# A change to a kernel

A Trainium2 kernel in raw Bass. Each change is traced through the code before it is run; then its result is given, and at the end why.

## The inputs

From the reference program:

~~~python
kernel_name = 'mk_gps_d1_gnn_r8_b77f11'
~~~

The reference program's inputs, by name, type and shape:

~~~text
x: float32 [1250, 768]
src: int32 [41250]
dst: int32 [41250]
L0_gnn_W1: float32 [768, 2048]
L0_gnn_att_src1: float32 [4, 512]
L0_gnn_att_dst1: float32 [4, 512]
L0_gnn_b1: float32 [2048]
L0_gnn_W2: float32 [2048, 768]
L0_gnn_att_src2: float32 [1, 768]
L0_gnn_att_dst2: float32 [1, 768]
L0_gnn_b2: float32 [768]
L0_mix_qkv_w: float32 [2304, 768]
L0_mix_qkv_b: float32 [2304]
L0_mix_proj_w: float32 [768, 768]
L0_mix_proj_b: float32 [768]
L0_mix_rf: float32 [256, 96]
L0_ffn_Wg: float32 [768, 4]
L0_ffn_bg: float32 [4]
L0_ffn_Wge: float32 [4, 768, 8]
L0_ffn_bge: float32 [4, 8]
L0_ffn_W1: float32 [32, 768, 384]
L0_ffn_b1: float32 [32, 384]
L0_ffn_W2: float32 [32, 384, 768]
L0_ffn_b2: float32 [32, 768]
~~~

## The kernel

This version passes the check below. Parts that the changes do not touch are left out, as marked.

~~~python
from contextlib import ExitStack
import concourse.bass as bass
from concourse import mybir
F32 = mybir.dt.float32
F16 = mybir.dt.float16
BF16 = mybir.dt.bfloat16
I32 = mybir.dt.int32
ALU = mybir.AluOpType
ACT = mybir.ActivationFunctionType
AX = mybir.AxisListType
N = 1250
NT = 10
P = N // NT
D = 768
KD = D // 128
H1 = 4
C1 = 512
F1 = H1 * C1
KF = F1 // 128
# ... lines 20 to 24 left out
RB = 5
EROWS = 324
EG = 3
EGP = EROWS // EG
WIN = 32
NW = 40
SPLIT = 4
SLO = 314
# ... lines 33 to 35 left out
MD = D // MH
RF = 256
NE = 32
NG = 4
EPG = NE // NG
# ... lines 41 to 43 left out
SLOT = 128
# ... lines 45 to 47 left out
XR = 3
# ... lines 49 to 54 left out
        self.eng, self.sem, self.base, self.i, self.per, self.j = eng, sem, 0, 0, 0, 0
# ... lines 56 to 66 left out
class FirstWeights:
    def __init__(self, cx, wide, rest):
        square = lambda a: a.rearrange("p (t d) -> p t d", d=P)
        self.rows = [wide[:, 0:2 * N].rearrange("p (r n) -> p r n", n=N)]
# ... lines 71 to 74 left out
        self.e_ready, self.exp_done, self.w_ready = (cx.sem("gat1_" + s) for s in ("e_ready", "exp_done", "w_ready"))
        self.rows_loaded = [cx.sem(f"gat1_rows_loaded{b}") for b in range(2)]
        self.c_loaded = [cx.sem(f"gat1_c_loaded{b}") for b in range(2)]
class Ctx:
    def __init__(self, nc):
        self.nc, self.sems = nc, []
# ... lines 81 to 86 stand in the diff
        with self.nc.Block(no_gpsimd_drain=True):
            pass
def rows_dma(eng, dst, src, sem):
    eng.dma_start(dst[0:PM], src[0:PM]).then_inc(sem, 16)
    eng.dma_start(dst[PM:P], src[PM:P]).then_inc(sem, 16)
def sb(nc, st, name, shape, dt=F32):
    return st.enter_context(nc.sbuf_tensor(name, shape, dt))
def pb(nc, st, name, shape, dt=F32):
    return st.enter_context(nc.psum_tensor(name, shape, dt))
def refine_rstd(step, dve, rstd, std, veps, tmp):
    step(dve.reciprocal(rstd, std))
    step(dve.tensor_tensor(tmp, rstd, rstd, ALU.mult))
# ... lines 99 to 105 stand in the diff
    stats_done, aggr_done, veps_done, sqrt_done, scale_ready, xn_ready, transposed, used_dve, used_act, id_done = (
# ... lines 107 to 124 stand in the diff
        mv = sb(nc, st, "mv", [P, NT, 2])
        std = sb(nc, st, "std", [P, NT])
# ... lines 127 to 136 left out
        key = sb(nc, st, "edge_key", [EGP, EG, ER])
        slo = sb(nc, st, "edge_slo", [EGP, EG, ER])
        rng = sb(nc, st, "edge_rng", [EGP, 2, EG])
        row = sb(nc, st, "edge_row", [EGP, EG])
        row1 = sb(nc, st, "edge_row1", [EGP, 2, EG])
# ... lines 142 to 149 stand in the diff
        def load_edges(eng, t, v):
            for lo, hi_ in ((0, 96), (96, FULL)):
                eng.dma_start(t[lo:hi_, :, :].rearrange("p g e -> p (g e)"),
                              v[lo * PE_ROWS:hi_ * PE_ROWS].rearrange("(p e) -> p e", e=PE_ROWS)).then_inc(loaded, 16)
            eng.dma_start(t[FULL:FULL + 1, :, :].rearrange("p g e -> p (g e)")[:, 0:REST],
                          v[FULL * PE_ROWS:EDGES].unsqueeze(0)).then_inc(loaded, 16)
# ... lines 156 to 164 left out
        def _(pool):
# ... lines 166 to 170 left out
            pool.memset(ident[:], 0.0).then_inc(id_done, 1)
            pool.wait_ge(id_done, 1)
            pool.affine_select(out=ident[:], in_=ident[:], compare_op=ALU.not_equal, fill=1.0, base=0,
                               pattern=[[-1, 128]], channel_multiplier=1).then_inc(id_done, 1)
            pool.iota(ikey[:], [[1, 128]], base=0, channel_multiplier=0, **kw)
            pool.iota(islo[:], [[1, SLO]], base=0, channel_multiplier=0, **kw)
            pool.iota(off[:], [[WIN * SPLIT, NW]], base=0, channel_multiplier=0, **kw)
            pool.memset(czero[:], 0.0)
            pool.wait_ge(span_ready, 1)
            pool.partition_all_reduce(allb[:], best[:], EGP, bass.bass_isa.ReduceOp.max).then_inc(span_max, 1)
        @block.vector
        def _(dve):
            step = Chain(dve, dve_step)
            dve.wait_ge(loaded, 6 * 16)
            step(dve.tensor_copy(df[:], di[:]))
            step(dve.tensor_copy(sf[:], si[:]))
            step(dve.tensor_scalar(hi[:], sf[:], float(SLO), None, ALU.is_ge))
# ... lines 188 to 232 left out
            for g in range(EG):
                step(dve.tensor_scalar(c1[:], win[:], float(WIN - 1), rng[:, 0, g:g + 1], ALU.add, ALU.is_ge))
                step(dve.scalar_tensor_tensor(c1[:], win[:], rng[:, 1, g:g + 1], c1[:], ALU.is_le, ALU.mult))
                for e in range(2):
                    ins = dve.scalar_tensor_tensor(best[:, e, :], c1[:], row1[:, e, g:g + 1], best[:, e, :],
# ... lines 238 to 244 left out
            dve.memset(keyT[:, EROWS:EROWS + 2 * RB], -1.0)
            dve.memset(sloT[:, EROWS:EROWS + 2 * RB], 0.0)
            for j, dest in enumerate((keyT, sloT)):
                dve.wait_ge(turned, j + 1)
# ... lines 249 to 266 stand in the diff
            act.wait_ge(blank, 2)
            load_edges(act, si, src)
            for t in range(1, NT, 2):
                rows_dma(act, xa[:, t, :], x[t * P:(t + 1) * P, :], x_loaded[t])
# ... lines 271 to 312 left out
def numerator(nc, cx, tag, half, rfT, qT, kv, attn, load_next):
    HH, A, HT = MH // 2, MD + 1, NT // 2
    feat, exped, num, num_used = (cx.sem(tag + s) for s in ("feat", "exped", "num", "num_used"))
    dve_step = cx.sem(tag + "num_step")
    with ExitStack() as st:
# ... lines 318 to 359 left out
        def _(dve):
            step = Chain(dve, dve_step)
            dve.sem_inc(num_used, 2)
            with dve.Fori(0, HH // 2) as i:
                step.start(i, 8)
                for b in range(2):
                    for j in range(2):
# ... lines 367 to 369 left out
                        step(dve.reciprocal(den[:, j, :], den[:, j, :]))
                        dve.tensor_tensor(attn[:, j * HT:(j + 1) * HT, bass.ds((i * 2 + b) * MD + half * HH * MD, MD)],
# ... lines 372 to 384 stand in the diff
        junk = sb(nc, st, "proj_junk", [128, 2, D])
# ... lines 386 to 391 left out
        def _(sp):
# ... lines 393 to 396 left out
            for t in range(NT):
                b = t % XR
                if t < KF // KC:
                    sp.dma_start(w2s[:, t * KC:(t + 1) * KC, :],
                                 W2[t * KC * 128:(t + 1) * KC * 128, :].rearrange("(k p) n -> p k n", p=128)
                                 ).then_inc(w2_loaded[t], 16)
                sp.wait_ge(summed, 2 * t + 2)
                rows_dma(sp, x1_dram[t * P:(t + 1) * P, :], xr[:, b, :], stores[b])
# ... lines 405 to 412 stand in the diff
                b = t % 2
# ... lines 414 to 418 left out
                last.then_inc(turned, 1)
# ... lines 420 to 445 left out
        def _(dve):
# ... lines 447 to 460 left out
            def attention_columns(k):
# ... lines 462 to 465 left out
                for side in range(2):
# ... lines 467 to 469 left out
                    dve.tensor_tensor_reduce(out=junk[:, side, :], in0=w2s[:, k, :], in1=a2[:, side, :], scale=1.0,
                                             scalar=0.0, op0=ALU.mult, op1=ALU.add,
                                             accum_out=wa2[:, k, side:side + 1]).then_inc(wa2_step, 1)
            turn(0)
            turn(1)
            dve.wait_ge(loaded, 32)
            dve.tensor_tensor(bias[:, 0, :], bias[:, 0, :], bias[:, 1, :], ALU.add).then_inc(biased, 1)
            dve.wait_ge(biased, 1)
            for t in range(NT):
# ... lines 479 to 486 stand in the diff
    for c in range(3):
        cols = slice(c * D + half * HW, c * D + (half + 1) * HW)
# ... lines 489 to 495 stand in the diff
    SCALE = MD ** -0.5
    RING = 4
# ... lines 498 to 509 stand in the diff
    KH = KD // 2
    slice_loaded = [cx.sem(tag + f"slice_loaded{k}") for k in range(KD // 2)]
    with ExitStack() as st:
        qT = sb(nc, st, tag + "qT", [A, HH, N])
        kv = sb(nc, st, tag + "kv", [128, HH, 2, A])
        with ExitStack() as st1:
# ... lines 516 to 521 left out
            vs = sb(nc, st1, tag + "vs", [P, HH, A])
            kT = sb(nc, st1, tag + "kT", [A, HH, P])
            phik = sb(nc, st1, tag + "phik", [P, HH, RF])
            zero = sb(nc, st1, tag + "zero", [P, 128])
# ... lines 526 to 531 left out
            KV = [pb(nc, st1, tag + f"KV{j}", [128, 2, 2, A]) for j in range(2)]
# ... lines 533 to 554 left out
            def _(pool):
                pool.memset(zero[:], 0.0).then_inc(consts, 1)
                pool.memset(vs[:], 1.0).then_inc(consts, 1)
            @block.vector
            def _(dve):
                step = Chain(dve, dve_step)
                dve.wait_ge(b_loaded, 48 * (half + 1))
                if half == 0:
# ... lines 563 to 568 stand in the diff
                    def window(i):
                        win = half * PER * NT + i
                        second, end = span(dve, win)
                        def rows(r):
# ... lines 573 to 603 left out
                    for t in range(NT):
# ... lines 605 to 611 left out
                        for c, (done, turned, evac, squared, ready) in enumerate(pair):
                            dve.wait_ge(squared, t + 1)
                            step(dve.tensor_reduce(nrm[:, c, :], sq[:, c, :, :], AX.X, ALU.add))
                            dve.tensor_scalar(qs[:, c, :, MD:A], nrm[:, c, :].unsqueeze(2), -0.5, None, ALU.mult
# ... lines 616 to 622 stand in the diff
                                          ).then_inc(v_evac, 1)
# ... lines 624 to 626 left out
                dve.wait_ge(kv_step, NT)
                for j in range(2):
                    dve.tensor_copy(kv[:, 2 * j:2 * j + 2, :, :], KV[j][:]).then_inc(kv_copied, 1)
# ... lines 630 to 657 left out
            def _(pe):
# ... lines 659 to 677 left out
                def features(t, j):
# ... lines 679 to 681 left out
                    for h in range(2):
                        last = pe.matmul(PH[:, h, :], kT[:, 2 * j + h, :], rfT[:], start=True, stop=True,
                                         skip_group_check=True)
                    last.then_inc(phi, 1)
                def keys_values(t, stop):
                    pe.wait_ge(exped, 2 * t + 2)
                    pe.wait_ge(v_evac, t + 1)
                    for h in range(HH):
                        for m in range(2):
# ... lines 691 to 700 stand in the diff
                        def rows(fresh):
# ... lines 702 to 713 left out
                        with pe.Fori(second, end, RB) as _:
                            rows(False)
                        pe.matmul(S[:, 0:16], czero[:], islo[:, 0:16], start=False, stop=True, skip_group_check=True
                                  ).then_inc(counted, 1)
# ... lines 718 to 723 stand in the diff
                        if more:
                            gemm(0, t + 1, q_done, q_evac)
                        window(PER * t, *span(pe, half * PER * NT + PER * t))
# ... lines 727 to 730 left out
                        window(PER * t + 1, *span(pe, half * PER * NT + PER * t + 1))
                        features(t, 1)
                        if more:
                            gemm(2, t + 1, v_done, v_evac)
# ... lines 735 to 741 stand in the diff
    MASK0, MAX_PER, MAX_PAIR, MT_PAIR = 1, 3, 16, 17
    J = 2 * H1
# ... lines 744 to 751 left out
    rows_loaded, looped, masked, maxed, turned, copied, m_ready, m_turned, m_copied, m_stored, consts = (
        cx.sem("mask_" + s) for s in ("rows_loaded", "looped", "masked", "maxed", "turned", "copied", "m_ready",
                                      "m_turned", "m_copied", "m_stored", "consts"))
    w_loaded = [cx.sem(f"first_w_loaded{b}") for b in range(2)]
# ... lines 756 to 759 left out
    with ExitStack() as st:
        wide, rest = space
# ... lines 762 to 771 left out
        rows = h[H1 - 1][:].rearrange("p t c -> p (t c)")[:, 0:H1 * N].rearrange("p (h n) -> p h n", n=N)
# ... lines 773 to 780 left out
        B = lambda hd, i, j: w[hd % 2][:, i * HK:(i + 1) * HK, j * HC:(j + 1) * HC]
# ... lines 782 to 785 left out
        def _(sp):
# ... lines 787 to 795 left out
            load_w(1)
# ... lines 797 to 802 stand in the diff
                sp.wait_ge(turned, 3 * (t - 1))
# ... lines 804 to 839 left out
        def _(dve):
# ... lines 841 to 846 left out
            def weight_sum(hd, i):
                W = WT[hd % 2]
# ... lines 849 to 862 left out
            def largest(i):
                t, hd = i // H1, i % H1
                if hd == 0:
                    if 1 <= t < NT - 1:
                        loop(t + 1)
                    dve.wait_ge(masked, t + 1)
                if i == 0:
                    dve.wait_ge(rows_loaded, 64)
                else:
                    dve.wait_ge(maxed, i)
                dve.tensor_tensor_reduce(out=junk[:], in0=rows[0:P, hd, :], in1=mk[t % 2], scale=1.0,
                                         scalar=-3.0e38, op0=ALU.subtract, op1=ALU.max,
                                         accum_out=big[:, t, hd:hd + 1]).then_inc(maxed, 1)
            def some_largest(n, part):
                first = MAX_PER * (n - MASK0)
# ... lines 878 to 894 left out
            dve.tensor_tensor(S3, xnT[:, 0:HK, 0:TOK], S3, ALU.subtract).then_inc(s_ready, 1)
            dve.wait_ge(s_ready, 2)
# ... lines 897 to 905 stand in the diff
                                  ALU.subtract).then_inc(gat.e_ready, 1)
            def weights(t):
                dve.wait_ge(gat.exp_done, t + 1)
                dve.wait_ge(gat.c_loaded[t], 32)
                dve.tensor_tensor(gat.wt[t], gat.e[t], gat.cnt[t], ALU.mult).then_inc(gat.w_ready, 1)
            for n in range(PAIRS):
                hd, i = n // HT, n % HT
                tile_of(n, c11, p2_done, 0, 0, Y2)
# ... lines 914 to 922 stand in the diff
                if n == PAIRS - 2:
                    for b in range(2):
# ... lines 925 to 938 stand in the diff
                    dve.wait_ge(maxed, H1 * NT)
                    dve.wait_ge(al_kept, 1)
                    step(dve.tensor_tensor(big[:], big[:], al[:, :, H1:2 * H1], ALU.add))
# ... lines 942 to 948 left out
        def _(act):
# ... lines 950 to 974 left out
            for n in range(PAIRS):
# ... lines 976 to 983 left out
                for t in range(NT):
# ... lines 985 to 993 stand in the diff
                for k in range(HK):
                    last = pe.matmul(bank[:, 0:HC], stationary(k), moving[:, k, :], start=fresh and k == 0,
                                     stop=k == HK - 1, skip_group_check=True)
                last.then_inc(done, 1)
            def first(n):
# ... lines 999 to 1062 left out
            for n in range(PAIRS):
# ... lines 1064 to 1075 left out
                if n == MAX_PAIR:
                    pe.wait_ge(copied, NT)
                    pe.wait_ge(m_ready, 1)
                    for j in range(3):
                        for t in range(width[j]):
# ... lines 1081 to 1093 stand in the diff
        brow = sb(nc, st, "gat1_brow", [128, F1])
        rows = [gat.rows[0], sb(nc, st, "gat1_rows1", [128, 2, N])[:]]
# ... lines 1096 to 1128 left out
        def _(pool):
            pool.memset(w2[:, :, D + 2:D + 4], 0.0).then_inc(ext_ready, 1)
            pool.tensor_copy(w2[:, :, D // 2:D // 2 + 2], wa2[:]).then_inc(ext_ready, 1)
        @block.vector
# ... lines 1133 to 1138 stand in the diff
                if t == 0:
                    dve.wait_ge(rows_loaded[hb], (hd - hb) * 16 + 32)
                dve.wait_ge(e_ready, g)
                step(dve.tensor_tensor(u, al[:, :, bass.ds(hd, 1)].to_broadcast([P, NT, P]),
                                       rows[hb][0:P, 0:1, t * P:(t + 1) * P].to_broadcast([P, NT, P]), ALU.add))
                step(dve.scalar_tensor_tensor(u, u, SLOPE, u, ALU.mult, ALU.max))
                dve.wait_ge(w_ready, g - 1)
                dve.tensor_tensor(e[b], u, rows[hb][0:P, 1:2, t * P:(t + 1) * P].to_broadcast([P, NT, P]),
                                  ALU.subtract).then_inc(e_ready, 1)
            def weights(hd, t):
                b, g = t % 2, hd * NT + t
                dve.wait_ge(exp_done, g + 1)
                dve.wait_ge(c_loaded[b], hd * (2 * HT16) + 32 * (t // 2 + 1))
                dve.wait_ge(agg, g + 1)
                dve.tensor_tensor(wt[b], e[b], cnt[b], ALU.mult).then_inc(w_ready, 1)
# ... lines 1154 to 1170 left out
            def body(hd, hb, first, last):
                for t in range(NT):
                    if t + 2 < NT:
# ... lines 1174 to 1179 stand in the diff
                    elif not last:
                        weights(hd + 1, t + 2 - NT)
# ... lines 1182 to 1184 left out
        def _(act):
            act.sem_inc(t_evac, 2)
# ... lines 1187 to 1192 stand in the diff
                        exp_scores(hd, t + 2)
                    elif not last:
                        exp_scores(hd + 1, t + 2 - NT)
                    b = t % 2
                    act.wait_ge(mn_ready, hd * NT + (t + 3))
                    act.activation(mn[b][:], mn[b][:], ACT.Exp).then_inc(exp_mn, 1)
                    act.wait_ge(turned, hd * NT + (t + 3))
                    if not (first and t < 2):
                        act.wait_ge(stored[b], hd * HT16 + 16 * (t // 2))
                    act.activation(oT[b][:], T[b][:], ACT.Copy).then_inc(t_evac, 1)
                    act.wait_ge(t_evac, hd * NT + (t + 3))
# ... lines 1204 to 1211 stand in the diff
            pe.sem_inc(turned, 2)
            def aggregate(hd, t):
                b, g = t % 2, hd * NT + t
                pe.wait_ge(w_ready, g + 1)
# ... lines 1216 to 1238 left out
def load_second_weights(eng, c, W2, w, w_loaded):
    KC, HW = 4, D // 2
    for j in range(2):
        eng.dma_start(w[:, c * KC:(c + 1) * KC, j * (HW + 2):j * (HW + 2) + HW],
                      W2[c * KC * 128:(c + 1) * KC * 128, j * HW:(j + 1) * HW].rearrange("(k p) n -> p k n", p=128)
# ... lines 1244 to 1250 stand in the diff
    in_loaded = [first_loaded, cx.sem("gat2p_in1")]
    s_loaded = [cx.sem(f"gat2p_s{k}") for k in range(4)]
# ... lines 1253 to 1259 left out
    turned, copied, stored = (cx.sem("gat2p_" + s) for s in ("turned", "copied", "stored"))
# ... lines 1261 to 1264 left out
    with ExitStack() as st:
# ... lines 1266 to 1271 left out
        S = flat[:, 2 * KH * W:2 * KH * W + PART]
# ... lines 1273 to 1280 left out
        B = lambda i, j: w[:, i * KH:(i + 1) * KH, j * W:(j + 1) * W]
        A = lambda n, i, j: pair[n % 2][:, i, j * PART:(j + 1) * PART]
# ... lines 1283 to 1285 left out
        block = st.enter_context(nc.Block(no_gpsimd_drain=True))
        @block.sync
# ... lines 1288 to 1293 stand in the diff
            def load_sums(n):
                sp.wait_ge(s1_kept, 16 * (n + 1))
# ... lines 1296 to 1328 left out
        def _(dve):
# ... lines 1330 to 1350 left out
            def largest(t):
                if t >= 1:
                    dve.wait_ge(maxed, t)
                dve.tensor_tensor_reduce(out=junk[:], in0=row[0:P, :], in1=mask[:, t, :], scale=1.0, scalar=-3.0e38,
                                         op0=ALU.subtract, op1=ALU.max, accum_out=big[:, t:t + 1]).then_inc(maxed, 1)
# ... lines 1356 to 1374 left out
            def c12_of(n):
                tile_of(n, c12, p3_done, 0, 1, X[n % 2], C(n, 0, 1), 0)
            c22_of(0)
            for j in range(3):
                dve.wait_ge(turned, j + 1)
# ... lines 1380 to 1390 stand in the diff
                largest(t)
            c12_of(1)
            for t in (6, 7):
                largest(t)
# ... lines 1395 to 1515 left out
        self.eng, self.sem, self.n = eng, sem, 0
# ... lines 1517 to 1522 left out
def gat2_route_phase(nc, cx, al2, rows_m, u, e0, wt0, cnt0, e_ready, exp_done, w_ready, c_loaded, c_dram, h2, x1, x_loaded, rows_t, rows_loaded, wg, wge, bg, bge, xn2_dram,
                     out, ident, b2s, b2_loaded, b2_dram, comb, cT, codes, posm, etab, offs, total, ntile, tstart,
                     load_experts, out_stored, spare):
    BATCHES = ((0, 4), (4, 7), (7, 10))
    EARLY = 5
    UNITS = [((0, 1), 0), ((0, 1), 1), ((2, 3), 0), ((2, 3), 1), ((4, 5), 0), ((4, 5), 1), ((6,), 0), ((6,), 1)]
    L = NG + NE
    TG = NT * NG
# ... lines 1531 to 1533 left out
    (stats_done, sqrt_done, scale_ready, xn_ready, turned, t_evac, w_loaded, lg_done, lg_added, zeroed, zstored) = (
        cx.sem("rn_" + s) for s in
        ("stats_done", "sqrt_done", "scale_ready", "xn_ready", "turned", "t_evac", "w_loaded", "lg_done", "lg_added",
         "zeroed", "zstored"))
    xn_stored = [cx.sem(f"rn_stored{b}") for b in range(2)]
    (consts, exp_in, exp_out, cum_ready, counted, comb_ready, y_done, y_added, pre, cmp_zero) = (
        cx.sem("rt_" + s) for s in
        ("consts", "exp_in", "exp_out", "cum_ready", "counted", "comb_ready", "y_done", "y_added", "pre", "cmp_zero"))
# ... lines 1542 to 1557 left out
        zero = sb(nc, st, "rn_zero", [SLOT, 384])
# ... lines 1559 to 1575 left out
        rest = sb(nc, st, "rt_rest", [P, TG, EPG])
# ... lines 1577 to 1661 left out
            def step(ins):
                steps.after(steps.put(ins))
            def scores(t):
                b = t % 2
                dve.wait_ge(e_ready, t)
                step(dve.tensor_tensor(u, al2[:, :, 0:1].to_broadcast([P, NT, P]),
                                       rows_t[0:P, t * P:(t + 1) * P].unsqueeze(1).to_broadcast([P, NT, P]), ALU.add))
                step(dve.scalar_tensor_tensor(u, u, SLOPE, u, ALU.mult, ALU.max))
                if t >= 2:
                    dve.wait_ge(w_ready, t - 1)
                dve.tensor_tensor(e[b], u, rows_m[0:P, t * P:(t + 1) * P].unsqueeze(1).to_broadcast([P, NT, P]),
                                  ALU.subtract).then_inc(e_ready, 1)
            def weights(t):
                b = t % 2
                dve.wait_ge(exp_done, t + 1)
                dve.wait_ge(c_loaded[b], 32 * (t // 2 + 1))
                if t >= 2:
                    dve.wait_ge(agg, t - 1)
                dve.tensor_tensor(wt[b], e[b], cnt[b], ALU.mult).then_inc(w_ready, 1)
# ... lines 1681 to 1700 left out
            def logits(t):
                if t == 0:
                    dve.wait_ge(w_loaded, 64)
                dve.wait_ge(lg_done, t + 1)
                dve.tensor_tensor(gl[:, t, :], LG[:, 0:NG], brow[0:P, 0:NG], ALU.add)
                dve.tensor_tensor(el[:, t * NG:(t + 1) * NG, :].rearrange("p g e -> p (g e)"), LG[:, NG:L],
                                  brow[0:P, NG:L], ALU.add).then_inc(lg_added, 1)
# ... lines 1708 to 1854 left out
            def exp_scores(t):
                act.wait_ge(e_ready, t + 1)
                act.activation(e[t % 2], e[t % 2], ACT.Exp).then_inc(exp_done, 1)
# ... lines 1858 to 1928 left out
            def logits(t):
                pe.wait_ge(t_evac, use_of(t) + 1)
                if t == 0:
                    pe.wait_ge(w_loaded, 64)
                if t >= 1:
                    pe.wait_ge(lg_added, t)
                given[0] += 1
                for k in range(KD):
                    last = pe.matmul(LG, xT[t % 2][:, k, :], w[:, k, :], start=(k == 0),
                                     stop=(k == KD - 1))
                last.then_inc(lg_done, 1)
# ... lines 1940 to 2009 left out
    w1, w2 = weights
    eng.dma_start(w1[b], W1[e, :, :, :].rearrange("o p k n -> p (o k) n")).then_inc(w_loaded[b], 16)
    eng.dma_start(w2[b], W2[e, :, :, :].rearrange("o p k n -> p (o k) n")).then_inc(w_loaded[b], 16)
def expert_phase(nc, cx, W1, W2, weights, early, b1T, w_loaded, b1_loaded, xn2_dram, out, out_stored, x1, comb, cT, b2s,
# ... lines 2014 to 2022 left out
    LATE = 7
    UNITS = [((7, 8), 0), ((7, 8), 1), ((9,), 0), ((9,), 1)]
    w1, w2 = weights
# ... lines 2026 to 2267 left out
def build(nc, ins, out):
    x = ins["x"]
    dram = lambda name, *shape: nc.dram_tensor(name, shape, F32).ap()
    with ExitStack() as st:
        cx = Ctx(nc)
        x1_dram = dram("x1_dram", N, D)
        alT_dram = dram("alT_dram", 2 * H1, N)
        mT_dram = dram("mT_dram", H1, N)
        al2T_dram = dram("al2T_dram", 2, N)
        m2T_dram = dram("m2T_dram", 1, N)
        ct_dram = dram("ct_dram", NW * 128, SLO)
# ... lines 2279 to 2282 left out
        ident = sb(nc, st, "ident", [128, 128])
        wa2 = sb(nc, st, "gnn_wa2", [128, KF, 2])
        wa = sb(nc, st, "gnn_wa", [128, KD, 2 * H1])
        with ExitStack() as st1:
            st_x = ExitStack()
            xnT = st_x.enter_context(nc.sbuf_tensor("xnT", [128, KD, N], F32, side="right"))
            with ExitStack() as st2:
# ... lines 2290 to 2295 stand in the diff
                rfT = sb(nc, st2, "mix_rfT", [MD + 1, RF])
                xr = sb(nc, st2, "proj_x", [P, XR, D])
                xr_loaded = [cx.sem(f"proj_x_loaded{b}") for b in range(XR)]
                counting = (sb(nc, st2, "count_ikey", [128, 128]), sb(nc, st2, "count_islo", [128, SLO], F16),
                            sb(nc, st2, "count_off", [128, NW]), sb(nc, st2, "count_zero", [128, 128], BF16))
                w_proj = w_qkv[:, :, 0:2, :].rearrange("p k c n -> p k (c n)")
                rf_loaded, proj_loaded, mix_b_loaded = (
                    cx.sem(s) for s in ("mix_rf_loaded", "proj_w_loaded", "mix_b_loaded"))
                mix_loaded = [cx.sem(f"mix_w_loaded{c}") for c in range(3)]
                def load_half(half):
                    return lambda eng: load_mix_weights(eng, half, ins["L0_mix_qkv_w"], ins["L0_mix_qkv_b"], w_qkv,
                                                        b_qkv, mix_loaded, mix_b_loaded)
                def load_proj(eng):
                    eng.dma_start(w_proj, ins["L0_mix_proj_w"].rearrange("(k p) n -> p k n", p=128)
                                  ).then_inc(proj_loaded, 16)
# ... lines 2311 to 2324 stand in the diff
            wide, rest = sb(nc, st1, "first_wide", [128, 5 * N]), sb(nc, st1, "first_rest", [128, KD * C1 * 7 // 4])
# ... lines 2326 to 2340 stand in the diff
        codes = sb(nc, st, "codes", [P, NT, NE, 6], BF16)
        posm = sb(nc, st, "posm", [P, NT, NE])
        etab = sb(nc, st, "etab", [1, NTAB], I32)
# ... lines 2344 to 2363 left out
        with ExitStack() as st1:
# ... lines 2365 to 2368 left out
            rows_m = scratch[:, 0:N]
            u, e0, wt0, cnt0 = (scratch[0:P, i * N:(i + 1) * N].rearrange("p (t d) -> p t d", d=P) for i in range(1, 5))
            rows_loaded = cx.sem("gat2_rows_loaded")
            m_loaded, e_ready, exp_done, w_ready = (
                cx.sem("gat2_" + s) for s in ("m_loaded", "e_ready", "exp_done", "w_ready"))
            c_loaded = [cx.sem(f"gat2_c_loaded{b}") for b in range(2)]
# ... lines 2375 to 2381 stand in the diff
                             load_experts, out_stored, h0[:, 0:2 * KF * P])
        for b in range(EARLY, NB):
# ... lines 2384 to 2388 left out
def kernel(**inputs):
# ... lines 2390 to 2393 left out
    ins = {k: nc.dram_tensor(f"in_{k}", a.shape, mybir.dt.from_np(a.dtype), kind="ExternalInput").ap()
# ... lines 2395 to 2399 left out
~~~

## The check

Each version is built for the chip and then run in the instruction-level simulator with its race detector on. The run must end, and the outputs must be finite and agree with the reference within bounds. A version can fail by a data race, a semaphore race, a deadlock, NaN or inf, wrong values, a read of memory that it has not written, or a refusal by the build. The simulator fills memory that was never written with NaN and refuses most reads of bytes that still belong to an earlier tile.

## Change 1, to the kernel above

~~~diff
--- before.py
+++ after.py
@@ -81,6 +81,9 @@
     def sem(self, name):
         self.sems.append(self.nc.alloc_semaphore(name=name))
         return self.sems[-1]
+    def release(self, sems):
+        self.nc.clear_and_free_semaphores(sems)
+        self.sems = [s for s in self.sems if s not in sems]
     def clear(self):
         self.nc.clear_and_free_semaphores(self.sems)
         self.sems = []
@@ -99,7 +102,23 @@
     step(dve.tensor_tensor(tmp, tmp, veps, ALU.mult))
     step(dve.tensor_scalar(tmp, tmp, -0.5, 1.5, ALU.mult, ALU.add))
     step(dve.tensor_tensor(rstd, rstd, tmp, ALU.mult))
-def norm_phase(nc, cx, x, ident, xnT, src, dst, keyT, sloT, spans, counting, rf_dram, rfT, rf_loaded, load_next):
+DIV_SHIFT = 10
+DIV = (1 << DIV_SHIFT) // RB + 1
+def window_steps(step, dve, allb, spi, spans):
+    assert all(n * DIV >> DIV_SHIFT == n // RB for n in range(EROWS + RB))
+    step(dve.tensor_scalar(allb[:, 0, :], allb[:, 0, :], -1.0, 1000.0, ALU.mult, ALU.add))
+    step(dve.tensor_scalar(allb[:, 0, :], allb[:, 0, :], float(EROWS - 2 * RB), None, ALU.min))
+    step(dve.tensor_tensor(allb[:, 1, :], allb[:, 1, :], allb[:, 0, :], ALU.subtract))
+    step(dve.tensor_scalar(allb[:, 1, :], allb[:, 1, :], 0.0, float(RB - 1), ALU.max, ALU.add))
+    step(dve.tensor_scalar(spi[:, 0, :], allb[:, 1, :], float(DIV), None, ALU.mult))
+    step(dve.tensor_scalar(spi[:, 1, :], spi[:, 0, :], DIV_SHIFT, None, ALU.logical_shift_right))
+    step(dve.tensor_copy(allb[:, 1, :], spi[:, 1, :]))
+    step(dve.tensor_scalar(allb[:, 1, :], allb[:, 1, :], 2.0, float(RB), ALU.max, ALU.mult))
+    step(dve.tensor_tensor(allb[:, 1, :], allb[:, 1, :], allb[:, 0, :], ALU.add))
+    step(dve.tensor_scalar(allb[:, 0, :], allb[:, 0, :], float(RB), None, ALU.add))
+    step(dve.tensor_copy(spans[:], allb[0:1, :, :].rearrange("p e w -> p (e w)")))
+def norm_phase(nc, cx, x, ident, xnT, src, dst, keyT, sloT, spans, counting, rf_dram, rfT, rf_loaded, allb,
+               span_max, load_next):
     GROUPS = ((0, 3), (3, 7), (7, 10))
     RING = 3
     x_loaded = [cx.sem(f"norm_x_loaded{t}") for t in range(NT)]
@@ -107,18 +126,15 @@
         cx.sem(f"norm_{s}") for s in
         ("stats_done", "aggr_done", "veps_done", "sqrt_done", "scale_ready", "xn_ready", "transposed", "used_dve",
          "used_act", "id_done"))
-    blank, loaded, iotas, key_ready, turned, span_ready, span_max, copied = (
+    blank, loaded, iotas, key_ready, turned, span_ready, copied = (
         cx.sem("edge_" + s) for s in
-        ("blank", "loaded", "iotas", "key_ready", "turned", "span_ready", "span_max", "copied"))
+        ("blank", "loaded", "iotas", "key_ready", "turned", "span_ready", "copied"))
     dve_step = cx.sem("norm_dve_step")
     ikey, islo, off, czero = counting
     PE_ROWS = EG * ER
     FULL = EDGES // PE_ROWS
     REST = EDGES - FULL * PE_ROWS
-    DIV_SHIFT = 10
-    DIV = (1 << DIV_SHIFT) // RB + 1
     assert FULL < EGP and EGP * EG == EROWS
-    assert all(n * DIV >> DIV_SHIFT == n // RB for n in range(EROWS + RB))
     with ExitStack() as st:
         xa = sb(nc, st, "xa", [P, NT, D])
         stats = sb(nc, st, "stats", [P, NT, 2, 6])
@@ -142,8 +158,6 @@
         win = sb(nc, st, "edge_win", [EGP, NW])
         c1 = sb(nc, st, "edge_c1", [EGP, NW])
         best = sb(nc, st, "edge_best", [EGP, 2, NW])
-        allb = sb(nc, st, "edge_allb", [EGP, 2, NW])
-        spi = sb(nc, st, "edge_spi", [EGP, 2, NW], I32)
         tp = [[pb(nc, st, f"tp{b}{h}", [128, 3, P]) for h in range(2)] for b in range(2)]
         T = [pb(nc, st, f"edge_T{j}", [128, EROWS]) for j in range(2)]
         block = st.enter_context(nc.Block(no_gpsimd_drain=True))
@@ -249,18 +263,6 @@
                 dve.tensor_copy(dest[:, 0:EROWS].rearrange("k (p g) -> k g p", g=EG),
                                 T[j][:].rearrange("k (g p) -> k g p", g=EG)).then_inc(copied, 1)
             copy(8)
-            dve.wait_ge(span_max, 1)
-            step(dve.tensor_scalar(allb[:, 0, :], allb[:, 0, :], -1.0, 1000.0, ALU.mult, ALU.add))
-            step(dve.tensor_scalar(allb[:, 0, :], allb[:, 0, :], float(EROWS - 2 * RB), None, ALU.min))
-            step(dve.tensor_tensor(allb[:, 1, :], allb[:, 1, :], allb[:, 0, :], ALU.subtract))
-            step(dve.tensor_scalar(allb[:, 1, :], allb[:, 1, :], 0.0, float(RB - 1), ALU.max, ALU.add))
-            step(dve.tensor_scalar(spi[:, 0, :], allb[:, 1, :], float(DIV), None, ALU.mult))
-            step(dve.tensor_scalar(spi[:, 1, :], spi[:, 0, :], DIV_SHIFT, None, ALU.logical_shift_right))
-            step(dve.tensor_copy(allb[:, 1, :], spi[:, 1, :]))
-            step(dve.tensor_scalar(allb[:, 1, :], allb[:, 1, :], 2.0, float(RB), ALU.max, ALU.mult))
-            step(dve.tensor_tensor(allb[:, 1, :], allb[:, 1, :], allb[:, 0, :], ALU.add))
-            step(dve.tensor_scalar(allb[:, 0, :], allb[:, 0, :], float(RB), None, ALU.add))
-            step(dve.tensor_copy(spans[:], allb[0:1, :, :].rearrange("p e w -> p (e w)")))
             copy(9)
         @block.scalar
         def _(act):
@@ -372,13 +374,13 @@
                                           R[j][:, :, 0:MD], den[:, j, :].unsqueeze(2).to_broadcast([P, HT, MD]),
                                           ALU.mult).then_inc(num_used, 1)
             step.end(HH // 2)
-def proj_phase(nc, cx, attn, w, w_loaded, proj_b, gnn_b2, x, xr, x_loaded, x1_dram, ident, W2, a_src2, a_dst2, wa2):
+def proj_phase(nc, cx, attn, w, w_loaded, proj_b, gnn_b2, x, xr, x_loaded, x1_dram, ident, W2, a_src2, a_dst2, wa2, stores, done_with):
     (loaded, turned, copied_a, copied_d, projected, summed, biased) = (
         cx.sem("proj_" + s) for s in ("loaded", "turned", "copied_a", "copied_d", "projected", "summed", "biased"))
     a2_loaded, wa2_step = cx.sem("proj_a2_loaded"), cx.sem("proj_wa2_step")
-    stores = [cx.sem(f"proj_stores{b}") for b in range(XR)]
     KC = 4
     w2_loaded = [cx.sem(f"proj_w2_loaded{c}") for c in range(KF // KC)]
+    cx.release(done_with)
     with ExitStack() as st:
         w2s = sb(nc, st, "proj_w2s", [128, KF, D])
         a2 = sb(nc, st, "proj_a2", [128, 2, D])
@@ -405,8 +407,6 @@
                 if t + XR < NT:
                     sp.wait_ge(stores[b], 32 * (t // XR + 1))
                     rows_dma(sp, xr[:, b, :], x[(t + XR) * P:(t + XR + 1) * P, :], x_loaded[b])
-            for b in range(XR):
-                sp.wait_ge(stores[b], 32 * len(range(b, NT, XR)))
         @block.tensor
         def _(pe):
             def turn(t):
@@ -479,8 +479,8 @@
                 add(t)
                 if t + 2 < NT:
                     turn(t + 2)
-                if t >= 2:
-                    for k in range(2 * (t - 2), 2 * (t - 1)):
+                if 1 <= t <= KF // 2:
+                    for k in range(2 * (t - 1), 2 * t):
                         attention_columns(k)
 def load_mix_weights(sp, half, wqkvT, qkv_b, w, brow, w_loaded, b_loaded):
     HW = D // 2
@@ -489,7 +489,7 @@
         sp.dma_start(w[:, :, c, :], wqkvT[:, cols].rearrange("(k p) n -> p k n", p=128)).then_inc(w_loaded[c], 16)
         sp.dma_start(brow[:, c, :], qkv_b[cols].partition_broadcast(128)).then_inc(b_loaded, 16)
 def mix_half_phase(nc, cx, half, rfT, rf_loaded, xnT, ident, w, brow, w_loaded, b_loaded, attn, gnn_w1, a_src, a_dst,
-                   wa, keyT, sloT, spans, counting, ct_dram, load_next):
+                   wa, keyT, sloT, span_tiles, counting, ct_dram, load_next):
     HH = MH // 2
     HW = HH * MD
     A = MD + 1
@@ -498,12 +498,14 @@
     PER = NW // (2 * NT)
     tag = f"mix{half}_"
     (q_done, k_done, v_done, q_evac, k_evac, v_evac, qsq, ksq, q_ready, k_ready, q_turned, k_turned, qT_done, kT_done,
-     phi, exped, kv_step, kv_copied, consts) = (
+     phi, exped, kv_step, kv_copied, consts, kv_opened) = (
         cx.sem(tag + s) for s in
         ("q_done", "k_done", "v_done", "q_evac", "k_evac", "v_evac", "qsq", "ksq", "q_ready", "k_ready", "q_turned",
-         "k_turned", "qT_done", "kT_done", "k_phi", "k_exped", "kv_step", "kv_copied", "consts"))
+         "k_turned", "qT_done", "kT_done", "k_phi", "k_exped", "kv_step", "kv_copied", "consts", "kv_opened"))
     hot, used, counted, s_evac = (cx.sem(tag + "count_" + s) for s in ("hot", "used", "counted", "s_evac"))
     ikey, islo, off, czero = counting
+    spans, allb, spi, span_max = span_tiles
+    steps_ready = cx.sem(tag + "count_steps_ready")
     s_stored = [cx.sem(tag + f"count_stored{b}") for b in range(2)]
     dve_step = cx.sem(tag + "dve_step")
     a_loaded, wa_step = cx.sem(tag + "a_loaded"), cx.sem(tag + "wa_step")
@@ -563,6 +565,10 @@
                     dve.wait_ge(rf_loaded, 16)
                     step(dve.memset(rfT[MD:A, :], 1.0))
                 step(dve.tensor_scalar(brow[:, 0:2, :], brow[:, 0:2, :], SCALE, None, ALU.mult))
+                if half == 0:
+                    dve.wait_ge(span_max, 1)
+                    window_steps(step, dve, allb, spi, spans)
+                dve.sem_inc(steps_ready, 1)
                 dve.wait_ge(consts, 2)
                 with dve.register(tag + "count_turn_dve") as turn:
                     dve.reg_mov(turn, 1)
@@ -616,7 +622,9 @@
                                               ).then_inc(ready, 1)
                         window(PER * t)
                         dve.wait_ge(v_done, t + 1)
-                        if t >= 1:
+                        if t == 0:
+                            dve.wait_ge(kv_opened, 2)
+                        else:
                             dve.wait_ge(kv_step, t)
                         dve.tensor_tensor(vs[:, :, 0:MD], G[2][:].rearrange("p (h d) -> p h d", d=MD),
                                           brow[0:P, 2, :].rearrange("p (h d) -> p h d", d=MD), ALU.add
@@ -691,10 +699,6 @@
                             last = pe.matmul(KV[h // 2][:, h % 2, m, :], phik[:, h, m * 128:(m + 1) * 128],
                                              vs[:, h, :], start=False, stop=stop, skip_group_check=True)
                     last.then_inc(kv_step, 1)
-                pe.wait_ge(consts, 2)
-                for j in range(2):
-                    pe.matmul(KV[j][:].rearrange("p h m a -> p (h m a)"), zero[:],
-                              vs[:].rearrange("p h a -> p (h a)"), start=True, stop=False, skip_group_check=True)
                 with pe.register(tag + "count_turn_pe") as count:
                     pe.reg_mov(count, 1)
                     def window(i, second, end):
@@ -718,6 +722,12 @@
                     gemm(0, 0, q_done, q_evac)
                     gemm(1, 0, k_done, k_evac)
                     gemm(2, 0, v_done, v_evac)
+                    pe.wait_ge(consts, 2)
+                    for j in range(2):
+                        pe.matmul(KV[j][:].rearrange("p h m a -> p (h m a)"), zero[:],
+                                  vs[:].rearrange("p h a -> p (h a)"), start=True, stop=False, skip_group_check=True
+                                  ).then_inc(kv_opened, 1)
+                    pe.wait_ge(steps_ready, 1)
                     for t in range(NT):
                         more = t + 1 < NT
                         turn(0, t)
@@ -735,7 +745,7 @@
                         keys_values(t, not more)
         numerator(nc, cx, tag, half, rfT, qT, kv, attn, load_next)
 def first_layer_phase(nc, cx, W1, xnT, wa, ident, al, alT_dram, ct_dram, c_dram, mask_dram, mT_dram, h,
-                      space, gat):
+                      space, gat, x1_stored):
     HC, HK, HT = C1 // 2, KD // 2, NT // 2
     PAIRS = H1 * HT
     TOK = HT * P
@@ -797,6 +807,8 @@
             sp.wait_ge(rows_copied, CH)
             sp.dma_start(alT_dram, alT).then_inc(al_stored, 16)
             sp.wait_ge(al_stored, 16)
+            for b in range(XR):
+                sp.wait_ge(x1_stored[b], 32 * len(range(b, NT, XR)))
             for hd in range(H1):
                 sp.dma_start(rows[:, hd, :], alT_dram[hd, :].partition_broadcast(128)).then_inc(rows_loaded, 16)
             for t in range(2, NT):
@@ -897,9 +909,10 @@
             dve.tensor_tensor(S4[:], xnT[:, HK:KD, 0:TOK], S2[:], ALU.subtract).then_inc(s_ready, 1)
             dve.wait_ge(al_turned, 1)
             dve.tensor_copy(al[:], T[0][0:P, 0:NT * J].rearrange("p (t j) -> p t j", j=J)).then_inc(al_kept, 1)
-            def logits(t):
+            def raw_logits(t):
                 step(dve.tensor_tensor(gat.u, al[:, :, 0:1].to_broadcast([P, NT, P]),
                                        gat.rows[0][0:P, 0:1, t * P:(t + 1) * P].to_broadcast([P, NT, P]), ALU.add))
+            def slopes():
                 step(dve.scalar_tensor_tensor(gat.u, gat.u, SLOPE, gat.u, ALU.mult, ALU.max))
             def scores(t):
                 dve.tensor_tensor(gat.e[t], gat.u, gat.rows[0][0:P, 1:2, t * P:(t + 1) * P].to_broadcast([P, NT, P]),
@@ -914,9 +927,10 @@
                 some_largest(n, 0)
                 if n == PAIRS - 1:
                     dve.wait_ge(gat.e_ready, 1)
-                    logits(1)
-                    scores(1)
+                    raw_logits(1)
                 tile_of(n, c22, p5_done, 1, 1, Y5)
+                if n == PAIRS - 1:
+                    slopes()
                 dve.wait_ge(c22, n + 1)
                 tile_of(n, c21, p4_done, 1, 0, Y4)
                 some_largest(n, 1)
@@ -925,14 +939,13 @@
                         dve.wait_ge(mask_stores[b], 16 * (NT // 2))
                     dve.wait_ge(al_kept, 1)
                     dve.wait_ge(gat.rows_loaded[0], 32)
-                    logits(0)
+                    raw_logits(0)
+                    slopes()
                 if n == PAIRS - 1:
                     weights(0)
                 tile_of(n, c12, p3_done, 0, 1, Y5)
                 if n == PAIRS - 2:
                     scores(0)
-                if n == PAIRS - 1:
-                    weights(1)
                 if i >= 1 and hd + 1 < H1:
                     weight_sum(hd + 1, i - 1)
                 if n == MAX_PAIR - 1:
@@ -985,9 +998,8 @@
                     if turn_pair(t) == n:
                         keep_counts(t)
                 if n == PAIRS - 1:
-                    for t in range(2):
-                        act.wait_ge(gat.e_ready, t + 1)
-                        act.activation(gat.e[t], gat.e[t], ACT.Exp).then_inc(gat.exp_done, 1)
+                    act.wait_ge(gat.e_ready, 1)
+                    act.activation(gat.e[0], gat.e[0], ACT.Exp).then_inc(gat.exp_done, 1)
         @block.tensor
         def _(pe):
             def product(bank, stationary, moving, fresh, done):
@@ -1081,13 +1093,12 @@
                             last = pe.transpose(T[j][0:H1, t * P:(t + 1) * P], m[:, 4 * j + t, :], ident[0:P, 0:P])
                         last.then_inc(m_turned, 1)
 def gat1_phase(nc, cx, b1, h, al, alT_dram, mT_dram, c_dram, h1T_dram, ident, W2, wa2, w2, w2_loaded, ext_ready,
-               first_pair, first_loaded, gat):
+               first_pair, first_loaded, gat, stored):
     agg, mn_ready, exp_mn, elu_ready, turned, t_evac, dve_step, b_loaded = (
         cx.sem("gat1_" + s) for s in
         ("agg", "mn_ready", "exp_mn", "elu_ready", "turned", "t_evac", "dve_step", "b_loaded"))
     e_ready, exp_done, w_ready, rows_loaded, c_loaded = gat.e_ready, gat.exp_done, gat.w_ready, gat.rows_loaded, gat.c_loaded
     u, e, wt, cnt = gat.u, gat.e, gat.wt, gat.cnt
-    stored = [cx.sem(f"gat1_stored{b}") for b in range(2)]
     HC = C1 // 2
     HT16 = 16 * NT // 2
     with ExitStack() as st:
@@ -1133,6 +1144,8 @@
         def _(dve):
             step = Chain(dve, dve_step)
             dve.sem_inc(mn_ready, 2)
+            dve.tensor_tensor(e[1], u, rows[0][0:P, 1:2, P:2 * P].to_broadcast([P, NT, P]), ALU.subtract
+                              ).then_inc(e_ready, 1)
             dve.wait_ge(b_loaded, 16)
             def scores(hd, t, hb):
                 b, g = t % 2, hd * NT + t
@@ -1174,6 +1187,8 @@
                         scores(hd, t + 2, hb)
                     elif not last:
                         scores(hd + 1, t + 2 - NT, 1 - hb)
+                    if first and t == 0:
+                        weights(0, 1)
                     normalise(hd, t)
                     if t + 2 < NT:
                         weights(hd, t + 2)
@@ -1187,6 +1202,7 @@
             def exp_scores(hd, t):
                 act.wait_ge(e_ready, hd * NT + (t + 1))
                 act.activation(e[t % 2], e[t % 2], ACT.Exp).then_inc(exp_done, 1)
+            exp_scores(0, 1)
             def body(hd, hb, first, last):
                 for t in range(NT):
                     if t + 2 < NT:
@@ -1204,8 +1220,6 @@
                     act.dma_start(h1T_dram[t, :, :].rearrange("p (f d) -> p f d", d=P)[:, bass.ds(hd * 4, 4), :],
                                   oT[b][:]).then_inc(stored[b], 16)
             heads(body)
-            for b in range(2):
-                act.wait_ge(stored[b], H1 * HT16)
         @block.tensor
         def _(pe):
             pe.sem_inc(agg, 2)
@@ -1244,7 +1258,7 @@
                       ).then_inc(w_loaded, 16)
 def gat2_project_phase(nc, cx, w, w_loaded, ext_ready, h1T_dram, s_dram, mask_dram, ident, h2, al2T_dram, m2T_dram,
                        x1_dram, x1_all, x1, x_loaded, rows_t, rows_loaded, first_pair, first_loaded, scratch, c_dram,
-                       rows_m, u, e0, wt0, cnt0, m_loaded, e_ready, exp_done, w_ready, c_loaded):
+                       rows_m, u, e0, wt0, cnt0, m_loaded, e_ready, exp_done, w_ready, c_loaded, h1_stored):
     KH, HT, HW = KF // 2, NT // 2, D // 2
     W = HW + 2
     PART = KH * P
@@ -1288,6 +1302,7 @@
         def _(sp):
             def load_pair(n):
                 for i in range(2):
+                    sp.wait_ge(h1_stored[i], 16 * ((H1 - 1) * HT + n + 1))
                     sp.dma_start(pair[n % 2][:, i, :], h1T_dram[2 * n + i, :, :]).then_inc(in_loaded[n % 2], 16)
             def load_mask(t):
                 rows_dma(sp, mask[:, t, :], mask_dram[t, :, :], mask_loaded)
@@ -1380,11 +1395,10 @@
                 dve.tensor_copy(alT[:, 4 * j * P:(4 * j + width[j]) * P],
                                 T[j][:, 0:width[j], :].rearrange("p t d -> p (t d)")).then_inc(copied, 1)
             c22_of(1)
+            c12_of(0)
             dve.wait_ge(row_loaded, 16)
             dve.wait_ge(mask_loaded, 32 * NT)
-            largest(0)
-            c12_of(0)
-            for t in (1, 2):
+            for t in (0, 1, 2):
                 largest(t)
             c22_of(2)
             for t in (3, 4, 5):
@@ -2290,6 +2304,9 @@
                 keyT = sb(nc, st2, "keyT", [128, EROWS + 2 * RB])
                 sloT = sb(nc, st2, "sloT", [128, EROWS + 2 * RB])
                 spans = sb(nc, st2, "spans", [1, 2 * NW], I32)
+                allb = sb(nc, st2, "edge_allb", [EGP, 2, NW])
+                spi = sb(nc, st2, "edge_spi", [EGP, 2, NW], I32)
+                span_max = cx.sem("edge_span_max")
                 attn = sb(nc, st2, "attn", [P, NT, D])
                 w_qkv = sb(nc, st2, "mix_w", [128, KD, 3, D // 2])
                 b_qkv = sb(nc, st2, "mix_brow", [128, 3, D // 2])
@@ -2311,14 +2328,16 @@
                     for t in range(XR):
                         rows_dma(eng, xr[:, t, :], x[t * P:(t + 1) * P, :], xr_loaded[t])
                 norm_phase(nc, cx, x, ident, xnT, ins["src"], ins["dst"], keyT, sloT, spans, counting,
-                           ins["L0_mix_rf"], rfT, rf_loaded, load_half(0))
+                           ins["L0_mix_rf"], rfT, rf_loaded, allb, span_max, load_half(0))
                 for half in range(2):
                     mix_half_phase(nc, cx, half, rfT, rf_loaded, xnT, ident, w_qkv, b_qkv, mix_loaded, mix_b_loaded,
                                    attn, ins["L0_gnn_W1"], ins["L0_gnn_att_src1"], ins["L0_gnn_att_dst1"], wa, keyT,
-                                   sloT, spans, counting, ct_dram, load_half(1) if half == 0 else load_proj)
+                                   sloT, (spans, allb, spi, span_max), counting, ct_dram, load_half(1) if half == 0 else load_proj)
+                done_with = [s for s in cx.sems if s not in xr_loaded + [proj_loaded]]
+                x1_stored = [cx.sem(f"proj_stores{b}") for b in range(XR)]
                 proj_phase(nc, cx, attn, w_proj, proj_loaded, ins["L0_mix_proj_b"], ins["L0_gnn_b2"], x, xr,
-                           xr_loaded, x1_dram, ident, ins["L0_gnn_W2"], ins["L0_gnn_att_src2"], ins["L0_gnn_att_dst2"], wa2)
-            cx.clear()
+                           xr_loaded, x1_dram, ident, ins["L0_gnn_W2"], ins["L0_gnn_att_src2"], ins["L0_gnn_att_dst2"], wa2,
+                           x1_stored, done_with)
             al = sb(nc, st, "al", [P, NT, 2 * H1])
             h = [sb(nc, st if hd == 0 else st1, f"h_head{hd}", [128, NT, C1 + 1]) for hd in range(H1)]
             h0 = h[0][:].rearrange("p t c -> p (t c)")
@@ -2326,15 +2345,16 @@
             gat = FirstWeights(Ctx(nc), wide[:], rest[:])
             first_pair = h0[:, 0:2 * KF * P].rearrange("p (i n) -> p i n", i=2)
             first_layer_phase(nc, cx, ins["L0_gnn_W1"], xnT, wa, ident, al, alT_dram, ct_dram, c_dram, mask_dram,
-                              mT_dram, h, (wide[:], rest[:]), gat)
+                              mT_dram, h, (wide[:], rest[:]), gat, x1_stored)
             cx.clear()
             st_x.close()
             shared = st.enter_context(nc.sbuf_tensor("w2_and_experts", [128, KF * (D + 4)], F32, side="right"))
             w2 = shared[:].rearrange("p (k n) -> p k n", n=D + 4)
             w2_loaded, ext_ready, first_loaded = (
                 cx.sem("gat2p_" + s) for s in ("w_loaded", "ext_ready", "first_loaded"))
+            h1_stored = [cx.sem(f"gat1_stored{b}") for b in range(2)]
             gat1_phase(nc, cx, ins["L0_gnn_b1"], h, al, alT_dram, mT_dram, c_dram, h1T_dram, ident, ins["L0_gnn_W2"],
-                       wa2, w2, w2_loaded, ext_ready, first_pair, first_loaded, gat)
+                       wa2, w2, w2_loaded, ext_ready, first_pair, first_loaded, gat, h1_stored)
         x1_all = sb(nc, st, "x1", [128, NT, D])
         x1 = x1_all[0:P]
         x1_loaded = cx.sem("x1_loaded")
@@ -2375,7 +2395,7 @@
             gat2_project_phase(nc, cx, w2, w2_loaded, ext_ready, h1T_dram, s_dram, mask_dram, ident, h2, al2T_dram,
                                m2T_dram, x1_dram, x1_all, x1, x1_loaded, rows_t, rows_loaded, first_pair, first_loaded,
                                scratch, c_dram, rows_m, u, e0, wt0, cnt0, m_loaded, e_ready, exp_done, w_ready,
-                               c_loaded[0])
+                               c_loaded[0], h1_stored)
             gat2_route_phase(nc, cx, al2, rows_m, u, e0, wt0, cnt0, e_ready, exp_done, w_ready, c_loaded, c_dram, h2, x1, x1_loaded, rows_t, rows_loaded, ins["L0_ffn_Wg"],
                              ins["L0_ffn_Wge"], ins["L0_ffn_bg"], ins["L0_ffn_bge"], xn2_dram, out, ident, b2s,
                              b2_loaded, ins["L0_ffn_b2"], comb, cT, codes, posm, etab, offs, total, ntile, tstart,
~~~

### Trace

1. Hunks in order.
- `release` clears and frees a subset of `cx.sems`.
- `window_steps` holds the eleven span steps. `allb`, `spi` and `span_max` move from the norm phase to `build`, in the `st2` frame.
- norm drops `dve.wait_ge(span_max, 1)` and the steps.
- proj drops its final `stores` waits, releases `done_with`, and runs attention columns one tile earlier.
- mix adds `kv_opened` and `steps_ready`, and moves the two KV opening matmuls behind the first gemms.
- first layer waits `x1_stored` on SP. Its tile 1 work is cut to raw logits and slopes; `scores`, Exp and `weights` for tile 1 go to gat1.
- gat1 drops its final `stored` waits. gat2p waits `h1_stored` per pair and moves `c12_of(0)`.
- `build` drops one `cx.clear()`.

2. Does `window_steps` compute the same? The lines are identical and the assert is kept. `spans` is still `[1, 2*NW]`, and `allb[0:1]` flattens to 80 elements. It runs only for `half == 0`; half 1 reads the same `spans`.

3. Can PE read `spans` early? PE waits `steps_ready >= 1` before `turn(0, t)` and the first `span(pe, ...)`. DVE issues `sem_inc(steps_ready, 1)` after the last `step(...)`. A sequencer increment alone is not completion, so `step` must wait after its instruction. Its argument is emitted before the call, and `step(dve.reciprocal(den...))` is followed by a bare `tensor_tensor` reading `den`, so the wait belongs after the instruction. In half 1 `steps_ready` is a new semaphore and the increment is outside the `if`. Closed.

4. Does the KV opening race or deadlock? `vs` is memset by Pool under `consts`; PE waits `consts >= 2` and then reads `vs`. DVE first writes `vs` at t = 0 behind `kv_opened >= 2`, one increment per matmul, j = 0 and 1. At t = 1 it waits `kv_step >= 1`. PE reaches the opening after three gemms, none needing `vs`, and DVE's steps need only `span_max` from Pool. `start=True` still precedes every `start=False` matmul on KV. In a shared bank only bits would clear, not the finished G data. Closed.

5. Pool's `partition_all_reduce(allb, best)` increments `span_max`, which is now awaited only by DVE in mix half 0. `allb` outlives norm, so the output is safe. `best` belongs to norm's stack, and the block is `Block(no_gpsimd_drain=True)`. Can a mix tile overwrite `best` while Pool reads it? `best` lies past `xa` (30720 B), the stats and the edge tiles, while mix has `qT` and `kv` (about 23 KB for four heads) and then tiles on omitted lines. An overlap is possible. Whether the block end orders Pool's last instruction is not printed, and the Trainium skill does not say. In norm DVE still does `copy(8)` and `copy(9)` after issuing the span work, so Pool has time, but time is not order. This stays a risk.

6. Release. `done_with` is taken before `x1_stored` is created and excludes `xr_loaded` and `proj_loaded`, the two still used by loads in flight. Proj's own semaphores are allocated before `cx.release`, so none reuses a freed number inside proj. Reuse starts in first_layer, after proj's block. Could a `count_stored` DMA still be in flight at the clear? Proj waits on none of the mix semaphores, and the old code cleared them right after proj, so their final waits have to be in mix. Closed.

7. Proj stores. `xr` may be read by DMA after proj ends. Offsets from the `st2` base: keyT and sloT to 2680, spans, allb and spi to 3648, attn to 34368, w_qkv to 62016, b_qkv to 66624, rfT to 67648, xr to 76864. In the next frame `al` takes 320 and each `h` 20520, and `h[3]` is 61952 to 82472. `xr` lies inside `rows`, the first 20000 B of `h[3]`. SP waits `x1_stored[b] >= 32*len(range(b, NT, XR))`, that is 128, 96 and 96, before the `rows` loads. Count and address close it. A ones column of `h[3]` could not be set earlier, because `rows` would overwrite it.

8. Attention columns: t = 1 gives k = 0, 1; t = 8 gives 14, 15; t = 9 gives none. Sixteen columns in all. Chunk c is needed at t = 2c+1, and SP issues it in trip c, after `summed` for trips below c. No cycle.

9. Tile 1 in gat1. The first layer leaves `e_ready` 1, `exp_done` 1, `w_ready` 1, with `gat.u` holding sloped logits of tile 1. `raw_logits(1)` writes `u` after `e_ready >= 1`, so scores 0 has read it. In gat1 DVE writes `e[1]` and `e_ready` becomes 2. ACT's `exp_scores(0, 1)` waits 2 and gives `exp_done` 2. At t = 0 `scores(0, 2)` waits `e_ready >= 2` before overwriting `u`, and `w_ready >= 1` before `e[0]`. Then `weights(0, 1)` waits `exp_done >= 2`, `c_loaded[1] >= 32`, and `agg >= 2`, met by `pe.sem_inc(agg, 2)`. `scores(0, 3)` waits `w_ready >= 2`. At t = 0 `weights(0, 2)` waits `agg >= 3`, one aggregate, which needs `w_ready >= 1`. No cycle. SP's wait before reloading `cnt[1]` is on an omitted line.

10. h1 stores. `load_pair(n)` waits `16*(15 + n + 1)`: n = 0 gives 256, n = 4 gives 320, the full 20 stores per parity. ACT waits for each previous store on the same parity before issuing the next, so one semaphore never has two stores in flight, and a count means landed data. DRAM order is sound.

11. Does a gat2p tile overwrite `oT` while the last stores read it? `oT` sits beyond brow and rows1, around 147000 B from the base or higher. gat2p tiles may reach there, but their layout and the first writers are omitted. As with `xr`, the placement may be covered by `load_pair` waits; it is not decided by printed lines.

12. gat2p order: `c12_of(0)` needs `p3_done` only, and the three `largest` calls keep order 0, 1, 2 with their `maxed` chain. Moving a product evacuation earlier frees PE sooner. Space grows by 640 B in `st2`.

13. Everything whose lines are printed closes. The riskiest printed access is the `x1_dram` store reading `xr`, closed by the `x1_stored` wait before the `rows` loads. Two lifetimes rest on omitted lines, `best` under Pool first and `oT` under the last h1 stores; either would appear as a data race. The forecast is a pass, with that reservation.

Verdict before the run: it passes the check (chance of passing: 64 in 100).

### Result

The version failed with a data race.

~~~text
RaceCondition: Single-core race (core 0)
WRITE(mix0_a) without proper synchronization with prior op READ(edge_best) which is Pool instruction #17, but this WRITE is only synchronized with Pool instructions through #11. The current op is SDMA packets on HWDGE queue of SP (qSPDynamicHW) engines 0,1,2,3,4,5,6,7,8,9,10,11,12,13,14,15 (#20 on engine 0).
Prior Instruction I-89 :  PL PartitionAllReduce wait:S[edge_span_ready]>=1 out=[dt.float32@edge_allb_set:[[80, 108], [1, 80]]] in=[dt.float32@edge_best_set:[[80, 108], [1, 80]]] isa_opcode=240 verify=True op_name=PartitionAllReduce _channels=108 _reduce_op=ReduceOp.max  update:S[edge_span_max]++1
Current Instruction I-438 :  SP DMACopy out=[dt.float32@mix0_a_set:[[4096, 128], [1, 2048]]] in=[dt.float32@in_L0_gnn_att_src1_set:[[0, 128], [1, 2048]]] queue=qSPDynamicHW mode=Copy oob_is_err=True cce_op=AluOpType.bypass single_packet=False ant_dge_precooked=True  update:S[mix0_a_loaded]+=16
~~~

## Trying a fix

Step 5 found this fault: `edge_best` ends with norm's stack while Pool #17 may still read it, and SP's DMA into `mix0_a`, synchronized with Pool only through #11, takes its bytes. `best` needs the `st2` lifetime of `allb`; another wait would cost the deferral.

~~~diff
--- before.py
+++ after.py
@@ -119,5 +119,5 @@
     step(dve.tensor_copy(spans[:], allb[0:1, :, :].rearrange("p e w -> p (e w)")))
 def norm_phase(nc, cx, x, ident, xnT, src, dst, keyT, sloT, spans, counting, rf_dram, rfT, rf_loaded, allb,
-               span_max, load_next):
+               best, span_max, load_next):
     GROUPS = ((0, 3), (3, 7), (7, 10))
     RING = 3
@@ -158,5 +158,4 @@
         win = sb(nc, st, "edge_win", [EGP, NW])
         c1 = sb(nc, st, "edge_c1", [EGP, NW])
-        best = sb(nc, st, "edge_best", [EGP, 2, NW])
         tp = [[pb(nc, st, f"tp{b}{h}", [128, 3, P]) for h in range(2)] for b in range(2)]
         T = [pb(nc, st, f"edge_T{j}", [128, EROWS]) for j in range(2)]
@@ -2306,4 +2305,5 @@
                 spans = sb(nc, st2, "spans", [1, 2 * NW], I32)
                 allb = sb(nc, st2, "edge_allb", [EGP, 2, NW])
+                best = sb(nc, st2, "edge_best", [EGP, 2, NW])
                 spi = sb(nc, st2, "edge_spi", [EGP, 2, NW], I32)
                 span_max = cx.sem("edge_span_max")
@@ -2329,5 +2329,5 @@
                         rows_dma(eng, xr[:, t, :], x[t * P:(t + 1) * P, :], xr_loaded[t])
                 norm_phase(nc, cx, x, ident, xnT, ins["src"], ins["dst"], keyT, sloT, spans, counting,
-                           ins["L0_mix_rf"], rfT, rf_loaded, allb, span_max, load_half(0))
+                           ins["L0_mix_rf"], rfT, rf_loaded, allb, best, span_max, load_half(0))
                 for half in range(2):
                     mix_half_phase(nc, cx, half, rfT, rf_loaded, xnT, ident, w_qkv, b_qkv, mix_loaded, mix_b_loaded,
~~~

No mix tile can now take the bytes of `best`, and DVE waits `span_max` before any later frame opens. The `st2` frame grows by 320 B per partition in mix and proj, whose totals are not printed; `xr` moves to 67968 to 77184 and stays inside `rows`. The larger risk is a second race that the first hid, above all `oT` under the last h1 stores. Chance of passing: 66 in 100.

The patched version passed the check.

The run confirms that `best` beyond norm's stack ends the race; it was not run on a chip. The patch cures the fault and keeps the deferral, for 320 B per partition in `st2`. "another wait would cost the deferral" is too broad: an SP wait on `span_max` before the load into `mix0_a`, on lines left out, would leave DVE's wait deferred. The doubt over `oT` did not show.

## Why change 1 failed

The Trainium skill's GPSIMD page gives the rule: completion of a Pool instruction holds back what waits on its semaphore, and does not hold back the next Pool instruction. Before the change, norm's DVE stream ran `dve.wait_ge(span_max, 1)` ahead of `copy(9)`, so norm did not end for DVE until the reduce had read `best`. On a chip the unordered DMA could overwrite `best` while the cores read it and give wrong spans; that was not run.

The trace in hindsight. Step 5 found the lifetime of `best` under Pool against a mix tile, then left it as "a risk", and step 13 forecast a pass. It allowed that the block end might cover Pool. The printed diff showed that the deleted `dve.wait_ge(span_max, 1)` was the only printed wait on that completion inside norm, and `Block(no_gpsimd_drain=True)` shows that the Pool drain was switched off on purpose. "does not say" in step 5 holds for the block end; the GPSIMD page states what completion holds back.

Step 5 also thought of `qT` and `kv` and did not ask which engine writes first; the SP DMA that the message names was not ordered behind DVE's new wait. Step 13 named the `xr` read as the riskiest printed access, where `best` was the one that raced.

The second doubt, `oT` under the last h1 stores in step 11, stands in the patched version with its waits unchanged, and that version passed the check.

To carry over. When a wait on a Pool instruction's completion moves to a later phase, check every operand of that instruction, inputs included, that is freed at the end of the earlier phase. Every write that reuses the freed bytes, a DMA's included, must be ordered after that completion. With `no_gpsimd_drain=True`, look for a wait on it before the block ends or ahead of each such write, or let the operand live until a wait that all later writers of its bytes follow.
